# A change to a kernel

A Trainium2 kernel in raw Bass. Each change is traced through the code before it is run; then its result is given, and at the end why.

## The inputs

From the reference program:

~~~python
kernel_name = 'mk_conv_attn_hybrid_d2_conv_nchw512_r2_e1adaa'
~~~

The reference program's inputs, by name, type and shape:

~~~text
x: float32 [4, 256, 32, 32]
L0_conv_wk: float32 [128, 256]
L0_conv_bk: float32 [128]
L0_conv_wv: float32 [128, 256]
L0_conv_bv: float32 [128]
L0_conv_wq: float32 [128, 256]
L0_conv_bq: float32 [128]
L0_conv_wwg: float32 [128, 128]
L0_conv_bn1_g: float32 [128]
L0_conv_bn1_b: float32 [128]
L0_conv_bn1_m: float32 [128]
L0_conv_bn1_v: float32 [128]
L0_conv_wout: float32 [256, 128]
L0_conv_bout: float32 [256]
L0_conv_bn2_g: float32 [256]
L0_conv_bn2_b: float32 [256]
L0_conv_bn2_m: float32 [256]
L0_conv_bn2_v: float32 [256]
L1_attn_w_qkv: float32 [256, 768]
L1_attn_w_out: float32 [256, 256]
L1_attn_b_out: float32 [256]
L1_ffn_Wr: float32 [256, 8]
L1_ffn_W1: float32 [8, 256, 1024]
L1_ffn_b1: float32 [8, 1024]
L1_ffn_W2: float32 [8, 1024, 256]
L1_ffn_b2: float32 [8, 256]
~~~

## The kernel

This version passes the check below. Parts that the changes do not touch are left out, as marked.

~~~python
from contextlib import ExitStack
import concourse.bass as bass
from concourse import mybir
F32 = mybir.dt.float32
F16 = mybir.dt.float16
I32 = mybir.dt.int32
ALU = mybir.AluOpType
ACT = mybir.ActivationFunctionType
X_AXIS = mybir.AxisListType.X
P = 128
B, C, N = 4, 256, 1024
CC = C // P
NT = N // P
HALF = 512
# ... lines 15 to 19 left out
E, HID = 8, 1024
HC = HID // P
TT = 256
TILES = (2 * B * N) // TT + E - 1
REGION = B * N + TT
TABLE = TILES + 1
# ... lines 26 to 32 left out
MAX_AT = [[((st >= 4), int(st < 4 or st >= 12), (st - (4 if 4 <= st < 12 else 12)) % 16 * 2 + n)
           for n in range(2)] for st in range(16)]
ROW_AT = (4, 12)
PROJECT_AT, STATS_AT, SD_AT, RSTD_AT, NORM_AT, HIGH_AT = (0, 4, 7, 8), (6, 13), 13, 14, (14, 15, 16, 17), (16, 18)
TURN_AT, LOGIT_AT, PICK_AT, GATE_AT, RANK_AT = (18, 20, 22, 23), 24, (24, 26, 28, 29), 30, 30
ROW_USES = 48 + 1
# ... lines 39 to 48 stand in the diff
    def sem(name):
        return ctx.enter_context(nc.semaphore(name))
    def scratch(name, shape, dt):
        return nc.dram_tensor(name, shape, dt, kind="Internal").ap()
    q_hi_d, q_lo_d = scratch("q_hi_d", (B * C, N), F16), scratch("q_lo_d", (B * C, N), F16)
    k_hi_d, k_lo_d = scratch("k_hi_d", (B * C, N), F16), scratch("k_lo_d", (B * C, N), F16)
# ... lines 55 to 62 stand in the diff
            return ctx.enter_context(nc.sbuf_tensor(name, shape, dt))
        WB = sb("WB", [P, E, WE], F16)
        WORK = sb("WORK", [P, 17664], F32)
        PP = [ctx.enter_context(nc.psum_tensor(f"PP{i}", [P, 2 * HALF], F32)) for i in range(4)]
        identf = sb("identf", [P, P], F32)
        ident16 = sb("ident16", [P, P], F16)
        below16 = sb("below16", [P, P], F16)
        ones16 = sb("ones16", [P, P], F16)
        onesf = sb("onesf", [P, D], F32)
        wr16 = sb("wr16", [P, CC, 2, E], F16)
        b1c = sb("b1c", [P, E, HC], F32)
        vec = sb("vec", [P, 32], F32)
        small = sb("small", [P, 8, 8], F32)
        bst = sb("bst", [P, NT, 6], F32)
        mv = sb("mv", [P, NT, 2], F32)
        nmax = sb("nmax", [P, NT], F32)
        rsum = sb("rsum", [P, NT], F32)
        rinv = sb("rinv", [P, NT], F32)
        mxp = sb("mxp", [P, 16, 2], F32)
        mx = sb("mx", [P, 2, 16], F32)
# ... lines 83 to 91 stand in the diff
        cum16 = sb("cum16", [P, NT + 1, E], F16)
        pick16 = sb("pick16", [P, NT, E], F16)
        rt = sb("rt", [P, 7, NT, E], F32)
        rs = sb("rs", [P, 6, NT], F32)
        def word_view(a, n):
            return WORK[:, a:a + n]
        o = [0]
        def take(n):
            o[0] += n
            assert o[0] <= 17664
            return word_view(o[0] - n, n)
        X = take(2048).rearrange("p (c n) -> p c n", c=CC)
        QV = take(2048)
        q_sb, v_sb = QV[:, 0:N], QV[:, N:2 * N]
        kT = take(1024)
        PA = take(3072)
        prob = [PA[:, i * N:(i + 1) * N] for i in range(3)]
        y1 = PA[:, 0:N]
        lnT = PA[:, 0:2048].rearrange("p (c n) -> p c n", c=CC)
        tok = take(2048).rearrange("p (t c) -> p t c", t=NT)
        VT = tok
        QS = take(2048)
        ln = QS.rearrange("p (t c) -> p t c", t=NT)
        qs = QS.bitcast(F16).rearrange("p (u s n) -> p u s n", u=2, s=2)
        stage = take(2048).rearrange("p (u n) -> p u n", u=2)
        kTs = take(384).rearrange("p (u o) -> p u o", u=3)
        wqkv_sb = take(1536).rearrange("p (c n) -> p c n", c=CC)
        wqT = take(256).rearrange("p (c n) -> p c n", c=CC)
        wvT = take(256).rearrange("p (c n) -> p c n", c=CC)
        kwT = take(256).rearrange("p (c n) -> p c n", c=CC)
        woT = take(256).rearrange("p (c n) -> p c n", c=CC)
        kb = take(128)
        bob = take(256)
# ... lines 125 to 131 left out
        QP = take(4096).bitcast(F16).rearrange("p (u f h n) -> p u f h n", u=2, f=2, h=GH)
        VV = [take(1024).rearrange("p (j d) -> p j d", j=NT)]
        KP = [None, take(2048).bitcast(F16).rearrange(stacked, h=GH)]
        OS = take(2048).rearrange("p (g n) -> p g n", g=GROUPS)
        t1 = take(2048).rearrange("p (t c) -> p t c", t=NT)
        VV.append(take(1024).rearrange("p (j d) -> p j d", j=NT))
# ... lines 138 to 156 stand in the diff
        thr = TB[:, 32:48]
        seq, seqc = TB[:, 48:88], TB[:, 88:128]
# ... lines 159 to 173 stand in the diff
        ob = [take(1024).rearrange("p (c n) -> p c n", c=CC) for _ in range(2)]
        def parity(before):
            return before % 2 if isinstance(before, int) else ROW_USES - TAIL_USES
        def shared_bank(k):
            return PP[3][:, (k % 2) * HALF:(k % 2 + 1) * HALF]
        def hidden_bank(k):
            return PP[k // 2 % 2][:, (k % 2) * HALF:(k % 2) * HALF + TT]
        def turned_bank(u):
            return PP[3][:, u * HALF:(u + 1) * HALF].bitcast(F16)
        S = {}
        def s(name):
            if name not in S:
                S[name] = sem(name)
            return S[name]
        for name in ("ld_w ld_x0 ld_x1 x_used pool_const pe_prep dve_prep act_prep mv_prep "
                     "q_made v_made k_made q_kept v_kept k_kept sc_made max_kept exp_kept ks_kept "
                     "av_made y1_kept cv_made cv_kept x1_kept tk_made tk_kept_a tk_kept_v stat_kept "
                     "sd_kept ln_kept lnT_made lnT_kept_a lnT_kept_v qk_made qhi_kept qlo_kept vt_made "
                     "vt_kept_a vt_kept_v res0_kept st_res0 st_v st_q0 st_q1 "
                     "ld_stage0 ld_stage1 scaled split_hi split_lo st_last wts_split "
                     "ld_g0 ld_g1 sum_kept rin_kept rstd_kept ld_nm00 ld_nm01 ld_nm10 ld_nm11 st_made e_kept pv_made nrm_kept "
                     "c_made c_kept nm_kept nmT_made nmr_kept ld_wo ld_res0 pr_made stat1_kept "
# ... lines 196 to 203 stand in the diff
        BO, G2, BB2, M2, V2, S2, BE2 = (10 + 2 * i for i in range(7))
        @block.sync
        def _(sp):
            for name in PLACES.split():
                sp.sem_inc(s(name), FREE)
            col = lambda a: a.rearrange("(p o) -> p o", o=1)
            n_w = 0
            for dst, src in ((wq_raw, wq), (wv_raw, wv), (wk_raw, wk),
# ... lines 212 to 214 left out
                             (bob, b_out.rearrange("(o c) -> o c", o=1).broadcast_to((P, C))),
# ... lines 216 to 228 left out
            def load_x(n, c):
                sp.dma_start(X[:, c], xv[bass.ds(n, 1), :, c, :].rearrange("o p n -> p (o n)"))\
                  .then_inc(s(f"ld_x{c}"), 16)
            def load_q(b, g, par):
                for r, src in enumerate((q_hi_d, q_hi_d, q_lo_d)):
                    part = src[bass.ds(b * C + g * P, P), :].rearrange("(h d) (f n) -> d h f n", d=D, f=2)
# ... lines 235 to 237 left out
            def load_k(b, g, par):
                for r, src in enumerate((k_hi_d, k_lo_d, k_hi_d)):
                    part = src[bass.ds(b * C + g * P, P), :].rearrange("(h d) n -> d h n", d=D)
                    sp.dma_start(KP[par][r * D:(r + 1) * D], part).then_inc(s(f"ld_g{par}"), 16)
            def load_v(b, g, par):
                sp.dma_start(VV[par], v_d[bass.ds(b * N, N), g * P:(g + 1) * P]
# ... lines 244 to 248 left out
            def tokens(b, last):
# ... lines 250 to 253 left out
                else:
                    sp.wait_ge(s("x_used"), 2 * B)
                    for name, n in (("st_v", 16), ("st_q0", 64), ("st_q1", 64)):
# ... lines 257 to 260 left out
                sp.dma_start(res0_d[bass.ds(b * N, N), :].rearrange("(t p) c -> p t c", p=P), tok)\
                  .then_inc(s("st_res0"), 16)
                for u in range(4):
                    sp.wait_ge(s("qlo_kept"), FREE + b * 4 + (u + 1))
                    for k in range(2):
                        dst = qk_d[u // 2][k][bass.ds(b * C + (u % 2) * P, P), :]
# ... lines 267 to 272 left out
                sp.dma_start(v_d[bass.ds(b * N, N), :].rearrange("(t p) c -> p t c", p=P), VT)\
# ... lines 274 to 276 left out
            with sp.Fori(0, B - 1) as b:
# ... lines 278 to 280 left out
            sp.wait_ge(s("st_q0"), FREE + 64 * B)
            sp.wait_ge(s("st_q1"), FREE + 64 * B)
# ... lines 283 to 289 left out
            def store_res1(tail, n):
                sp.wait_ge(s("ln1_kept"), n * 4)
                sp.dma_start(res1_d[bass.ds(tail * N, N), :].rearrange("(t p) c -> p t c", p=P), t1)\
                  .then_inc(s("st_res1"), 16)
            def attend(b, first):
                for g in range(GROUPS):
# ... lines 296 to 298 left out
                    else:
# ... lines 300 to 303 left out
                        sp.sem_inc(s("t1_free"), 1)
                        sp.dma_start(t1, res0_d[bass.ds(b * N, N), :].rearrange("(t p) c -> p t c", p=P))\
# ... lines 306 to 310 left out
            with sp.Fori(1, B) as b:
# ... lines 312 to 315 left out
            sp.dma_start(b2b, b2.rearrange("(o e) c -> o e c", o=1).broadcast_to((P, E, C)))\
# ... lines 317 to 328 left out
            for e in range(E):
                r = sp.value_load(zrow[0:1, e:e + 1], min_val=0, max_val=E * REGION - TT)
                sp.dma_start(list_d[bass.ds(r, TT), :].rearrange("(a p) c -> p a c", p=P), zero)\
                  .then_inc(s("st_zero"), 16)
            sp.wait_ge(s("st_zero"), 16 * E)
# ... lines 334 to 359 stand in the diff
                for f in range(2):
                    sp.wait_ge(s("f_out"), FREE + b * 2 + (f + 1))
                    sp.dma_start(ov[bass.ds(b, 1), :, :, f * HALF:(f + 1) * HALF]
                                 .rearrange("o p c n -> p (o c) n"), ob[f]).then_inc(s(f"st_out{f}"), 16)
            sp.wait_ge(s("st_out0"), FREE + 16 * B)
            sp.wait_ge(s("st_out1"), FREE + 16 * B)
        @block.gpsimd
        def _(pool):
            def one_where(m, op, base):
                pool.affine_select(out=m[:, :], in_=m[:, :], compare_op=op, fill=1.0, base=base,
                                   pattern=[[-1, P]], channel_multiplier=1)
# ... lines 371 to 373 left out
            pool.memset(onesf[:, :], 1.0)
            pool.drain()
            one_where(identf, ALU.not_equal, 0)
            one_where(ident16, ALU.not_equal, 0)
            one_where(below16, ALU.is_ge, 0)
# ... lines 379 to 384 stand in the diff
            for e in [E - 2, E - 1] + list(range(E - 2)):
                for c in range(CC):
                    parts.append((e, w1[e].rearrange("(c p) n -> p c n", p=P)[:, c, :], c * HID, CC * HID))
                for c in range(2):
                    src = w2[e].rearrange("(k p) n -> p k n", p=P)[:, c * 4:c * 4 + 4, :]
                    parts.append((e, src, 2 * CC * HID + c * HID, HC * C))
# ... lines 391 to 397 left out
            for i, (e, _, at, gap) in enumerate(parts):
# ... lines 399 to 406 left out
            def normalise(g, f, n):
                out_at = OS[:, g, f * HALF:(f + 1) * HALF]
                pool.wait_ge(s("rin_kept"), n + 1)
                pool.tensor_tensor(out_at, out_at, rin, ALU.mult).then_inc(s("nrm_kept"), 1)
            def tail_low(n):
                for part in range(2):
                    here = slice(part * NT // 2, (part + 1) * NT // 2)
                    pool.wait_ge(s("hi_kept"), n * 2 + (part - 1))
                    pool.tensor_tensor(rows[:, here, 1, :], ln32[:, here], rows[:, here, 0, :], ALU.subtract)\
                        .then_inc(s("rows_kept"), 1)
# ... lines 417 to 427 stand in the diff
            normalise(0, 0, 0)
            normalise(0, 1, 1)
            normalise(1, 0, 2)
            with pool.Fori(1, B) as b:
# ... lines 432 to 436 left out
                scatter(b)
                scattered(b)
            normalise(1, 1, B * 4 - 1)
            for k in range(B * N // TT):
# ... lines 441 to 466 stand in the diff
            act.activation(vec[:, 24:27], vec[:, 24:27], ACT.Sqrt).then_inc(s("act_prep"), 1)
            act.wait_ge(s("dve_prep"), 2)
            def keep_q(n):
                act.wait_ge(s("q_made"), n + 1)
# ... lines 471 to 474 left out
            def split_weights(b, i):
# ... lines 476 to 479 left out
                hi = WB[:, bass.ds(e, 1), at:at + HID].rearrange("p o n -> p (o n)")
                act.activation(hi, w, ACT.Copy, scale=WSCALE)
                act.activation(w, w, ACT.Copy, scale=WSCALE).then_inc(s("split_hi"), 1)
            def tokens(b, last):
# ... lines 484 to 508 left out
                for u in range(4):
# ... lines 510 to 512 left out
                    act.activation(qs[:, u % 2, 0], PP[(u + 2) % 4][:, :], ACT.Copy,
                                   scale=C ** -0.5 if u < 2 else 1.0).then_inc(s("qhi_kept"), 1)
# ... lines 515 to 522 left out
            with act.Fori(0, B - 1) as b:
# ... lines 524 to 535 left out
            def tail_high(part, n):
                act.wait_ge(s("ln1_kept"), n * 4 + (2 * part - 2))
                if part == 0:
                    act.wait_ge(s("listed"), n)
                here = slice(part * NT // 2, (part + 1) * NT // 2)
                act.activation(rows[:, here, 0, :], ln32[:, here], ACT.Copy).then_inc(s("hi_kept"), 1)
            def keep_sums(g, f, n):
                act.wait_ge(s("pv_made"), n * 8 + (FREE + 8))
                act.wait_ge(s("nrm_kept"), FREE + n)
                act.activation(OS[:, g, f * HALF:(f + 1) * HALF], PP[2][:, 0:HALF], ACT.Copy)
                act.activation(rin, PP[2][:, HALF:2 * HALF], ACT.Copy).then_inc(s("sum_kept"), 1)
# ... lines 547 to 569 left out
            with act.Fori(1, B) as b:
# ... lines 571 to 579 left out
            def gelus(t, u, at):
                e = act.value_load(tile_e[0:1, at], min_val=0, max_val=E - 1)
                for k in range(HC):
                    act.wait_ge(s("h_made"), t * HC + (k + 1))
                    act.activation(hid[u][:, k], hidden_bank(k), ACT.Gelu,
                                   bias=b1c[:, bass.ds(e, 1), k], scale=1.0 / WSCALE)\
                       .then_inc(s("h_kept"), 1)
            gelus(0, 0, slice(0, 1))
            with act.Fori(0, (TILES - 1) // 2) as i:
                for u in (1, 0):
                    act.wait_ge(s("hs_kept"), FREE + i * 8 + (0 if u else 4))
                    gelus(i * 2 + (1 if u else 2), u, bass.ds(i * 2 + (1 if u else 2), 1))
            with act.Fori(0, B) as b:
                for f in range(2):
                    act.wait_ge(s("fT_made"), FREE + b * 2 + (f + 1))
                    act.wait_ge(s(f"st_out{f}"), FREE + b * 16)
                    act.activation(ob[f], PP[f][:, :].rearrange("p (c n) -> p c n", c=CC), ACT.Copy)\
                       .then_inc(s("f_out"), 1)
        @block.tensor
        def _(pe):
            def product(dst, pairs, sem_name=None):
                for n, (lhsT, rhs) in enumerate(pairs):
# ... lines 602 to 606 left out
            for c in range(CC):
                cols = slice(c * P, (c + 1) * P)
# ... lines 609 to 618 left out
            def halves(dst, w, src, sem_name):
                for h in range(2):
                    n = slice(h * HALF, (h + 1) * HALF)
                    product(dst[:, n], [(w(c), src[:, c, n]) for c in range(CC)],
                            sem_name if h else None)
            def project_x(n, first):
                for c in range(CC):
                    pe.wait_ge(s(f"ld_x{c}"), n * 16 + 16)
                    for dst, w, name in ((PP[0], wqT, "q_made"), (PP[1], wvT, "v_made")):
                        for h in range(2):
                            here = slice(h * HALF, (h + 1) * HALF)
                            mm = pe.matmul(dst[:, here], w[:, c], X[:, c, here],
# ... lines 631 to 635 left out
                for t in range(NT):
                    at = slice(t * P, (t + 1) * P)
                    product(PP[2][:, at], [(X[:, c, at], kwT[:, c]) for c in range(CC)],
                            "k_made" if t == NT - 1 else None)
            def tokens(b, last):
                def scores(i):
# ... lines 642 to 651 left out
                    for h in range(2):
                        product(PP[i % 3][:, h * HALF:(h + 1) * HALF],
                                [(v_sb[:, i * P:(i + 1) * P], q_sb[:, h * HALF:(h + 1) * HALF])],
                                "sc_made" if h else None)
                def weigh(i):
# ... lines 657 to 660 left out
                    for h in range(2):
                        mm = pe.matmul(PP[3][:, h * HALF:(h + 1) * HALF], kTs[:, i % 3],
                                       prob[i % 3][:, h * HALF:(h + 1) * HALF],
# ... lines 664 to 676 left out
                for c in range(CC):
# ... lines 678 to 684 left out
                    pe.sem_inc(s("x_used"), 1)
# ... lines 686 to 718 left out
            def max_half(n, k, f, par, before):
                h, i = n // 4, n % 4
                pe.matmul(next_bank(before), QP[0:QK_ROWS, par, f, h, i * P:(i + 1) * P],
                          KP[par][0:QK_ROWS, h, k * HALF:(k + 1) * HALF],
# ... lines 723 to 727 left out
            def tail_project(c, before, n):
                bank = next_bank(before)
                pe.wait_ge(s("nrm_kept"), FREE + n * 4 - (1 if c < 2 else 0))
                for t in range(2):
                    tok_at = slice((2 * c + t) * P, (2 * c + t + 1) * P)
                    product(bank[:, t * C:(t + 1) * C], [(OS[:, k, tok_at], wo_sb[:, k]) for k in range(CC)],
                            "c_made" if t else None)
            def tail_turn(c, before, n):
                bank = next_bank(before).bitcast(F16)
                pe.wait_ge(s("rows_kept"), n * 2 - (1 if c < 2 else 0))
                for t in range(2):
                    for q in range(4):
                        mm = pe.transpose(bank[:, (4 * t + q) * P:(4 * t + q + 1) * P],
                                          rows[:, 2 * c + t, q // 2, (q % 2) * P:(q % 2 + 1) * P], ident16[:, :])
# ... lines 742 to 755 left out
            def attend(b, first):
                before = ROW_USES if first else b * (2 * GROUP_USES + TAIL_USES) + (ROW_USES - TAIL_USES)
                uses[0] = 0
                def weigh_heads(g, st):
                    par, f, j = g % 2, st // 8, st % 8
                    pe.wait_ge(s("e_kept"), b * 64 + (g * 32 + st * 2 + 2))
                    if j == 0:
                        pe.wait_ge(s("sum_kept"), b * 4 + (FREE + g * 2 + f))
                    for h in range(GH):
                        pe.matmul(PP[2][h * D:(h + 1) * D, 0:HALF], VV[par][:, j, h * D:(h + 1) * D],
                                  PR[:, st % 2, h], start=(j == 0), stop=(j == 7))
                def sum_heads(st):
                    for h in range(GH):
                        mm = pe.matmul(PP[2][h * D:(h + 1) * D, HALF:2 * HALF], onesf[:, :],
                                       PR[:, st % 2, h], start=(st % 8 == 0), stop=(st % 8 == 7))
                    mm.then_inc(s("pv_made"), 1)
                for g in range(GROUPS):
                    for st in range(16):
# ... lines 774 to 778 left out
                        more, mf, _ = MAX_AT[st][0]
                        mg = (g + more) % 2
                        halves = [(n, k) for _, _, n in MAX_AT[st] for k in range(2)]
                        for pr in range(2):
                            if not (first and g + st == 0):
                                pe.wait_ge(s("e_kept"), b * 64 + (g * 32 + st * 2 + pr - 1))
                            for h in (2 * pr, 2 * pr + 1):
                                mm = pe.matmul(PP[pr][:, (h % 2) * HALF:(h % 2 + 1) * HALF],
# ... lines 787 to 821 left out
            pe.wait_ge(s("kone_kept"), 2)
            attend(0, True)
            with pe.Fori(1, B) as b:
                attend(b, False)
            pe.wait_ge(s("e_kept"), B * 64)
            for lhsT, at in ((VV[1][:, 7], 0), (None, HALF)):
                for h in range(GH):
                    mm = pe.matmul(PP[2][h * D:(h + 1) * D, at:at + HALF],
                                   onesf[:, :] if lhsT is None else lhsT[:, h * D:(h + 1) * D],
# ... lines 831 to 844 left out
            def expert(at):
                return pe.value_load(tile_e[0:1, at], min_val=0, max_val=E - 1)
            def weights(e, off, n):
                return WB[:, bass.ds(e, 1), off:off + n].rearrange("p o n -> p (o n)")
            def turn(t, u, n_load):
# ... lines 850 to 852 left out
                for q in range(4):
                    for a in range(2):
                        at = q * TT + a * P
                        mm = pe.transpose(turned_bank(u)[:, at:at + P],
                                          xs[u][:, a, q // 2, (q % 2) * P:(q % 2 + 1) * P], ident16[:, :])
# ... lines 858 to 867 left out
            def second(t, u, e):
                pe.wait_ge(s("hs_kept"), FREE + t * 4 + 4)
                for a in range(2):
                    product(PP[2][:, u * HALF + a * C:u * HALF + (a + 1) * C],
                            [(hs[u][:, d, k, a * P:(a + 1) * P], weights(e, 2 * CC * HID + (w * HC + k) * C, C))
                             for w, d in MEET for k in range(HC)], "y_made" if a else None)
            turn(0, 0, 16)
            first(0, 0, expert(slice(0, 1)))
            turn(1, 1, 16)
            with pe.Fori(0, (TILES - 1) // 2) as i:
                e0 = expert(bass.ds(i * 2, 1))
                e1 = expert(bass.ds(i * 2 + 1, 1))
                e2 = expert(bass.ds(i * 2 + 2, 1))
                first(i * 2 + 1, 1, e1)
                turn(i * 2 + 2, 0, i * 16 + 32)
                pe.wait_ge(s("y_kept"), FREE + i * 2)
                second(i * 2, 0, e0)
                first(i * 2 + 2, 0, e2)
                turn(i * 2 + 3, 1, i * 16 + 32)
                pe.wait_ge(s("y_kept"), FREE + i * 2)
                second(i * 2 + 1, 1, e1)
            pe.wait_ge(s("y_kept"), FREE + TILES - 2)
            second(TILES - 1, 0, expert(slice(TILES - 1, TILES)))
            with pe.Fori(0, B) as b:
                for f in range(2):
                    pe.wait_ge(s("f_kept"), FREE + b * 2 + (f + 1))
                    pe.wait_ge(s("f_out"), FREE + b * 2)
                    for c in range(CC):
                        for t in range(4):
                            mm = pe.transpose(PP[f][:, c * HALF + t * P:c * HALF + (t + 1) * P],
                                              tf[f][:, t, c * P:(c + 1) * P], identf[:, :])
                    mm.then_inc(s("fT_made"), 1)
        @block.vector
        def _(dve):
            def per_tile(a):
                return a.unsqueeze(2).broadcast_to((P, a.shape[1], E))
            def per_expert(a, n):
                return a.unsqueeze(1).broadcast_to((P, n, E))
            dve.wait_ge(s("pe_prep"), 1)
            dve.wait_ge(s("ld_w"), 16 * LOADS)
# ... lines 908 to 913 stand in the diff
            dve.tensor_scalar(vec[:, 25:27], vec[:, V2:V2 + 2], EPS, None, ALU.add)
            dve.tensor_scalar(wr16[:, :, 0, :], wr_raw, WSCALE, None, ALU.mult)
            dve.memset(cum16[:, 0, :], 0.0)
            dve.drain()
            dve.scalar_tensor_tensor(out=wr16[:, :, 1, :], in0=wr_raw, scalar=WSCALE, in1=wr16[:, :, 0, :],
                                     op0=ALU.mult, op1=ALU.subtract).then_inc(s("dve_prep"), 1)
# ... lines 920 to 922 left out
            dve.tensor_tensor(vec[:, S1:S1 + 1], vec[:, 27:28], vec[:, G1:G1 + 1], ALU.mult)
            dve.tensor_tensor(vec[:, S2:S2 + 2], vec[:, 28:30], vec[:, G2:G2 + 2], ALU.mult)
            dve.tensor_tensor(vec[:, BO:BO + 2], vec[:, BO:BO + 2], vec[:, M2:M2 + 2], ALU.subtract)
            dve.drain()
            dve.tensor_tensor(vec[:, M1:M1 + 1], vec[:, M1:M1 + 1], vec[:, S1:S1 + 1], ALU.mult)
            dve.tensor_tensor(vec[:, BO:BO + 2], vec[:, BO:BO + 2], vec[:, S2:S2 + 2], ALU.mult)
            dve.drain()
            dve.tensor_tensor(vec[:, BE1:BE1 + 1], vec[:, BB1:BB1 + 1], vec[:, M1:M1 + 1], ALU.subtract)
            dve.tensor_tensor(vec[:, BE2:BE2 + 2], vec[:, BO:BO + 2], vec[:, BB2:BB2 + 2], ALU.add)
# ... lines 932 to 935 left out
            dve.sem_inc(s("dve_prep"), 1)
# ... lines 937 to 941 left out
            def deviations(out_sem):
# ... lines 943 to 945 left out
                dve.tensor_scalar(small[:, 1], mv[:, :, 1], EPS, None, ALU.add).then_inc(s(out_sem), 1)
# ... lines 947 to 953 left out
            def keep_k(n):
                dve.wait_ge(s("k_made"), n + 1)
                dve.tensor_tensor(kT.rearrange("p (t o) -> p t o", t=NT), PP[2][:, :]
                                  .rearrange("p (t o) -> p t o", t=NT),
                                  kb.unsqueeze(1).broadcast_to((P, NT, P)), ALU.add).then_inc(s("k_kept"), 1)
            def tokens(b, last):
                def scale_keys(i):
# ... lines 961 to 965 left out
                    dve.tensor_scalar(kTs[:, i % 3], kT[:, i * P:(i + 1) * P], rinv[:, i:i + 1], None,
                                      ALU.mult).then_inc(s("ks_kept"), 1)
                for i in range(NT):
                    dve.wait_ge(s("sc_made"), b * NT + (i + 1))
                    dve.tensor_reduce(nmax[:, i:i + 1], PP[i % 3][:, :], X_AXIS, ALU.max, negate=True)\
# ... lines 971 to 975 left out
                for h in range(2):
                    n = slice(h * HALF, (h + 1) * HALF)
                    dve.tensor_scalar(y1[:, n], PP[3][:, n], vec[:, S1:S1 + 1], vec[:, BE1:BE1 + 1],
                                      ALU.mult, ALU.add).then_inc(s("y1_kept"), 1)
                for c in range(CC):
                    dve.wait_ge(s("cv_made"), b * 2 + (c + 1))
                    dve.scalar_tensor_tensor(out=X[:, c], in0=PP[c][:, :], scalar=vec[:, S2 + c:S2 + c + 1],
                                             in1=X[:, c], op0=ALU.mult, op1=ALU.add).then_inc(s("cv_kept"), 1)
# ... lines 984 to 993 left out
                dve.wait_ge(s("st_q0"), FREE + b * 64)
                dve.wait_ge(s("st_q1"), FREE + b * 64)
                for t in range(NT):
                    dve.tensor_scalar(ln[:, t], tok[:, t], mv[:, t, 0:1], small[:, 3, t:t + 1],
                                      ALU.subtract, ALU.mult).then_inc(s("ln_kept"), 1)
# ... lines 999 to 1003 left out
                dve.tensor_tensor(tok, tok, bob.unsqueeze(1).broadcast_to((P, NT, C)), ALU.add)\
                   .then_inc(s("res0_kept"), 1)
                for u in range(4):
                    dve.wait_ge(s("qhi_kept"), FREE + b * 4 + (u + 1))
                    dve.scalar_tensor_tensor(out=qs[:, u % 2, 1], in0=PP[(u + 2) % 4][:, :],
                                             scalar=C ** -0.5 if u < 2 else 1.0, in1=qs[:, u % 2, 0],
                                             op0=ALU.mult, op1=ALU.subtract).then_inc(s("qlo_kept"), 1)
# ... lines 1011 to 1015 left out
            with dve.Fori(0, B - 1) as b:
                tokens(b, False)
            tokens(B - 1, True)
            for name, n in (("st_v", 16), ("st_q0", 64), ("st_q1", 64), ("st_res0", 16)):
                dve.wait_ge(s(name), FREE + n * B)
            dve.wait_ge(s("split_lo"), 32)
            for par in range(2):
                dve.memset(KP[par][QK_ROWS:QK_ROWS + 1], MSCALE).then_inc(s("kone_kept"), 1)
# ... lines 1024 to 1029 left out
            def reduce_half(n, k, before):
                dve.tensor_reduce(mxp[:, n, k:k + 1], bank_made(before), X_AXIS, ALU.max)\
                   .then_inc(s("c_kept"), 1)
            def join_halves(f):
                dve.drain()
                dve.tensor_reduce(mx[:, f], mxp[:, :, :], X_AXIS, ALU.max, negate=True)
                dve.drain()
                dve.tensor_scalar(mx[:, f], mx[:, f], 1.0 / MSCALE, None, ALU.mult).then_inc(s("nm_kept"), 1)
            def keep_row(before, moved, n):
# ... lines 1039 to 1043 left out
                dve.sem_inc(s("nmr_kept"), 1)
            logit, oh1, oh2, val, rest, rk, tmp = [rt[:, i] for i in range(7)]
            def tail_project(c, before, n):
# ... lines 1047 to 1049 left out
                dve.tensor_tensor(t1[:, 2 * c:2 * c + 2], bank.rearrange("p (t c) -> p t c", t=2),
                                  t1[:, 2 * c:2 * c + 2], ALU.add).then_inc(s("c_kept"), 1)
            def tail_rstd(n):
# ... lines 1053 to 1055 left out
                dve.scalar_tensor_tensor(out=small[:, 4], in0=mv[:, :, 0], scalar=-1.0, in1=small[:, 3],
                                         op0=ALU.mult, op1=ALU.mult).then_inc(s("rstd_kept"), 1)
            def tail_turn(c, before):
                dve.tensor_copy(lnr[:, 2 * c:2 * c + 2], bank_made(before).bitcast(F16)
                                .rearrange("p (t s n) -> p t s n", t=2, s=4)).then_inc(s("c_kept"), 1)
            def tail_logits(before):
# ... lines 1062 to 1064 left out
                dve.tensor_tensor(logit, bank[:, :, 0], tmp, ALU.add).then_inc(s("c_kept"), 1)
            def largest(src, top):
                dve.drain()
                dve.tensor_reduce(top, src, X_AXIS, ALU.max)
# ... lines 1069 to 1071 left out
                dve.tensor_tensor(val, val, per_expert(w8[:, :], NT), ALU.mult)
            def mark(one_hot):
                dve.drain()
                dve.tensor_reduce(rs[:, 3], val, X_AXIS, ALU.max)
                dve.drain()
                dve.tensor_tensor(one_hot, per_expert(w8[:, :], NT), per_tile(rs[:, 3]), ALU.is_equal)
                dve.drain()
            def tail_pick(part):
                if part == 0:
                    largest(logit, rs[:, 0])
                elif part == 1:
                    mark(oh1)
                    dve.scalar_tensor_tensor(out=rest, in0=oh1, scalar=-BIG, in1=logit, op0=ALU.mult, op1=ALU.add)
                elif part == 2:
                    largest(rest, rs[:, 1])
                else:
                    mark(oh2)
                    dve.tensor_tensor(rs[:, 2], rs[:, 1], rs[:, 0], ALU.subtract)
                    dve.tensor_tensor(pick16[:, :, :], oh1, oh2, ALU.add)
                    dve.drain()
                    for t in range(NT):
                        dve.tensor_tensor(cum16[:, t + 1], cum16[:, t], pick16[:, t], ALU.add)
                        dve.drain()
# ... lines 1095 to 1102 stand in the diff
                dve.reciprocal(rs[:, 4], rs[:, 3])
                dve.drain()
                dve.tensor_copy(gate1[:, here], rs[:, 4])
                dve.tensor_tensor(gate2[:, here], rs[:, 4], rs[:, 2], ALU.mult)
                bank = bank_made(before)
                dve.tensor_copy(rk, bank[:, 0:NT * E].rearrange("p (t e) -> p t e", e=E)).then_inc(s("c_kept"), 1)
# ... lines 1109 to 1115 stand in the diff
                dve.drain()
                dve.tensor_reduce(rs[:, 0], tmp, X_AXIS, ALU.add)
# ... lines 1118 to 1123 stand in the diff
                if part == 0:
                    dve.wait_ge(s("sum_kept"), FREE + (n + 1))
                here = slice(part * P, (part + 1) * P)
                op = dve.reciprocal(rin[:, here], rin[:, here])
                if part == 3:
                    op.then_inc(s("rin_kept"), 1)
            def attend(b, first):
                before = ROW_USES if first else b * (2 * GROUP_USES + TAIL_USES) + (ROW_USES - TAIL_USES)
                uses[0] = 0
                for g in range(GROUPS):
                    for st in range(16):
                        f, j = st // 8, st % 8
                        halves = [(n, k) for _, _, n in MAX_AT[st] for k in range(2)]
# ... lines 1137 to 1169 left out
            with dve.Fori(1, B) as b:
# ... lines 1171 to 1187 left out
            dve.sem_inc(s("phase_b"), 1)
# ... lines 1189 to 1192 left out
            dve.tensor_copy(seqc, seq.bitcast(I32))
            dve.drain()
            over = cmp[:, 0:B * N // TT]
            dve.tensor_tensor(over, per_expert(cnt, B * N // TT), per_tile(thr), ALU.is_gt)
            dve.tensor_tensor(zrowf, cnt, ebase[:, :], ALU.add)
            dve.drain()
            dve.tensor_reduce(lists, over.rearrange("p k e -> p e k"), X_AXIS, ALU.add)
            dve.tensor_copy(zrow, zrowf)
            dve.drain()
            dve.tensor_tensor_scan(incl, one8, lists, 0.0, ALU.mult, ALU.add)
            dve.drain()
            dve.tensor_tensor(start, incl, lists, ALU.subtract)
            dve.tensor_scalar(seq, incl[:, E - 1:E].broadcast_to((P, TABLE)), -1.0, None, ALU.add)
# ... lines 1206 to 1208 left out
            dve.tensor_tensor(cmp, per_expert(incl, TABLE), per_tile(seqc), ALU.is_le)
            dve.drain()
            dve.tensor_reduce(te, cmp, X_AXIS, ALU.add)
            dve.drain()
            dve.tensor_tensor(cmp, cmp, per_expert(lists, TABLE), ALU.mult)
            dve.drain()
            dve.tensor_reduce(tk, cmp, X_AXIS, ALU.add)
# ... lines 1216 to 1218 left out
            dve.drain()
            dve.tensor_scalar(tk, tk, float(TT), None, ALU.mult)
            dve.drain()
            dve.scalar_tensor_tensor(out=tk, in0=te, scalar=float(REGION), in1=tk, op0=ALU.mult, op1=ALU.add)
            dve.drain()
# ... lines 1224 to 1241 stand in the diff
            def split_hidden(t, u):
                for j in range(HC // 2):
                    dve.wait_ge(s("h_kept"), t * HC + (2 * j + 2))
                    k = slice(2 * j, 2 * j + 2)
                    dve.tensor_copy(hs[u][:, 0, k], hid[u][:, k])
# ... lines 1247 to 1256 stand in the diff
                    op0=ALU.mult, op1=ALU.add).then_inc(s("y_kept"), 1)
# ... lines 1258 to 1284 stand in the diff
                            last = dve.scalar_tensor_tensor(
                                out=tf[f][:, t], in0=yg[f][:, k, t], scalar=rs[:, k, 4 * f + t:4 * f + t + 1],
                                in1=tf[f][:, t], op0=ALU.mult, op1=ALU.add)
                        if k == 0:
                            dve.drain()
                    last.then_inc(s("f_kept"), 1)
# ... lines 1291 to 1297 left out
def kernel(**inputs):
# ... lines 1299 to 1308 left out
    for i, (shape, dtype) in enumerate(_OUTS):
# ... lines 1310 to 1314 left out
~~~

## The check

Each version is built for the chip and then run in the instruction-level simulator with its race detector on. The run must end, and the outputs must be finite and agree with the reference within bounds. A version can fail by a data race, a semaphore race, a deadlock, NaN or inf, wrong values, a read of memory that it has not written, or a refusal by the build. The simulator fills memory that was never written with NaN and refuses most reads of bytes that still belong to an earlier tile.

## Change 1, to the kernel above

~~~diff
--- before.py
+++ after.py
@@ -39,10 +39,11 @@
 INVERT_AT = (1, 2, 3, 5)
 GROUP_USES = 2 * (32 + 1)
 TAIL_USES = 4 + 4 + 2
+ROW = 2 * C + 4
 FREE = 1
 PLACES = ("tk_made st_res1 pv_made fT_made st_v st_res0 rT_kept_v listed "
           "hs_kept st_out0 st_out1 f_kept qhi_kept qlo_kept vt_kept_a vt_kept_v idx_kept "
-          "nrm_kept sum_kept y_kept f_out st_q0 st_q1 y_made st_y0 st_y1")
+          "nrm_kept sum_kept y_kept f_out st_q0 st_q1 y_made y_out")
 def hybrid_block(nc, x, wk, bk, wv, bv, wq, bq, wwg, bn1_g, bn1_b, bn1_m, bn1_v, wout, bout,
                  bn2_g, bn2_b, bn2_m, bn2_v, w_qkv, w_out, b_out, wr, w1, b1, w2, b2, out):
     ctx = ExitStack()
@@ -55,8 +56,8 @@
     v_d = scratch("v_d", (B * N, C), F32)
     res0_d = scratch("res0_d", (B * N, C), F32)
     res1_d = scratch("res1_d", (B * N, C), F32)
-    list_d = scratch("list_d", (E * REGION, 2 * C), F16)
-    y_d = scratch("y_d", (TILES * TT, C), F32)
+    list_d = scratch("list_d", (E * REGION, ROW), F16)
+    y_d = scratch("y_d", (2 * B * N + 1, C), F32)
     late_d = scratch("late_d", (P, 2 * WE), F16)
     with ctx:
         def sb(name, shape, dt):
@@ -83,9 +84,10 @@
         nmr = sb("nmr", [16, P], F16)
         w8 = sb("w8", [P, E], F32)
         ebase = sb("ebase", [P, E], F32)
-        pick1 = sb("pick1", [P, B * NT, E], F32)
-        pick2 = sb("pick2", [P, B * NT, E], F32)
-        rank = sb("rank", [P, B * NT, E], F32)
+        toki = sb("toki", [P, B * NT], I32)
+        tokf = sb("tokf", [P, B * NT], F32)
+        placef = sb("placef", [P, 2, 2], F32)
+        place = sb("place", [P, 2, 2], I32)
         gate1 = sb("gate1", [P, B * NT], F32)
         gate2 = sb("gate2", [P, B * NT], F32)
         idx = sb("idx", [P, 2, NT], I32)
@@ -138,19 +140,27 @@
         KP[0] = take(2048).bitcast(F16).rearrange(stacked, h=GH)
         rin = take(512)
         wo_sb = take(512).rearrange("p (c n) -> p c n", c=CC)
-        rows = take(2048).bitcast(F16).rearrange("p (t s c) -> p t s c", t=NT, s=2)
+        ROWS = take(NT * ROW // 2)
+        whole_rows = ROWS.bitcast(F16).rearrange("p (t n) -> p t n", t=NT)
+        rows = whole_rows[:, :, 0:2 * C].rearrange("p t (s c) -> p t s c", s=2)
+        row_place = ROWS.rearrange("p (t n) -> p t n", t=NT)[:, :, C:C + 2]
         LATEW = WB[:, E - 2:E, :].rearrange("p e n -> p (e n)")
         PR = WB[:, E - 1].bitcast(F32).rearrange("p (u h n) -> p u h n", u=2, h=GH)
         ln32 = WB[:, E - 2, 0:4096].bitcast(F32).rearrange("p (t c) -> p t c", t=NT)
         lnr = WB[:, E - 2, 4096:8192].rearrange("p (t s n) -> p t s n", t=NT, s=4)
         o[0] = 0
-        xs = [take(512).bitcast(F16).rearrange("p (a s c) -> p a s c", a=2, s=2) for _ in range(2)]
+        XS = [take(ROW) for _ in range(2)]
+        whole_xs = [a.bitcast(F16).rearrange("p (a n) -> p a n", a=2) for a in XS]
+        xs = [a[:, :, 0:2 * C].rearrange("p a (s c) -> p a s c", s=2) for a in whole_xs]
+        xs_place = [a.rearrange("p (a n) -> p a n", a=2)[:, :, C:C + 2] for a in XS]
         xT = [take(512).bitcast(F16).rearrange("p (s n) -> p s n", s=4) for _ in range(2)]
         hid = [take(2048).rearrange("p (k n) -> p k n", k=HC) for _ in range(2)]
         hs = [take(2048).bitcast(F16).rearrange("p (s k n) -> p s k n", s=2, k=HC) for _ in range(2)]
         ysb = [take(512).rearrange("p (a c) -> p a c", a=2) for _ in range(2)]
         b2b = take(2048).rearrange("p (e c) -> p e c", e=E)
-        zero = take(512).bitcast(F16).rearrange("p (a c) -> p a c", a=2)
+        ZERO = take(ROW)
+        zero = ZERO.bitcast(F16).rearrange("p (a n) -> p a n", a=2)
+        zero_place = ZERO.rearrange("p (a n) -> p a n", a=2)[:, :, C:C + 1]
         TB = take(1408)
         cnt, lists = TB[:, 0:8], TB[:, 8:16]
         incl, start = TB[:, 16:24], TB[:, 24:32]
@@ -159,15 +169,10 @@
         te, tk = TB[:, 128:168], TB[:, 168:208]
         one8 = TB[:, 208:216]
         cmp = TB[:, 256:256 + TABLE * E].rearrange("p (s e) -> p s e", s=TABLE)
-        big = TB[:, 640:640 + 256].rearrange("p (t e) -> p t e", e=E)
-        big2 = TB[:, 896:896 + 256].rearrange("p (t e) -> p t e", e=E)
         tile_e = TB[:, 1152:1152 + TABLE].bitcast(I32)
         tile_row = TB[:, 1192:1192 + TABLE].bitcast(I32)
         zrow = TB[:, 1232:1240].bitcast(I32)
         zrowf = TB[:, 1240:1248]
-        slot = TB[:, 1248:1312].bitcast(I32).rearrange("p (k t) -> p k t", k=2)
-        slotf = TB[:, 1312:1376].rearrange("p (k t) -> p k t", k=2)
-        slot_now = TB[:, 1376:1392].bitcast(I32).rearrange("p (k t) -> p k t", k=2)
         o[0] = 0
         yg = [take(2048).rearrange("p (k t c) -> p k t c", k=2, t=4) for _ in range(2)]
         tf = [take(1024).rearrange("p (t c) -> p t c", t=4) for _ in range(2)]
@@ -196,8 +201,8 @@
                      "sd1_kept ln1_kept hi_kept rows_kept rT_made rT_kept_a rT_kept_v lg_made pick_kept "
                      "gexp_kept rk_made idx_kept st_list st_res1 phase_b cnt_made table_kept zero_kept "
                      "ld_last ld_b2 st_zero ld_xs0 ld_xs1 xT_made xT_kept h_made h_kept hs_kept "
-                     "y_made y_kept st_y0 st_y1 slot_kept idx_now ld_y0 ld_y1 ld_t0 ld_t1 f_kept "
-                     "fT_made f_out st_out0 st_out1 kone_kept scatter_on gather_on listed t1_free").split():
+                     "y_made y_kept st_y0 st_y1 places_kept y_out tile_on ld_y0 ld_y1 ld_t0 ld_t1 f_kept "
+                     "fT_made f_out st_out0 st_out1 kone_kept scatter_on second_on listed t1_free").split():
             s(name)
         block = ctx.enter_context(nc.Block())
         BQ, BV, BK, G1, BB1, M1, V1, S1, BE1 = range(9)
@@ -334,26 +339,23 @@
             sp.wait_ge(s("st_list"), 16 * 2 * NT * B)
             def load_rows(t, u, n_before):
                 r = sp.value_load(tile_row[0:1, t], min_val=0, max_val=E * REGION - TT)
-                sp.dma_start(xs[u], list_d[bass.ds(r, TT), :].rearrange("(a p) (s c) -> p a s c", p=P, s=2))\
+                sp.dma_start(whole_xs[u], list_d[bass.ds(r, TT), :].rearrange("(a p) n -> p a n", p=P))\
                   .then_inc(s(f"ld_xs{u}"), 16)
             load_rows(slice(0, 1), 0, 0)
             load_rows(slice(1, 2), 1, 0)
             with sp.Fori(0, (TILES - 1) // 2) as i:
                 for u in range(2):
                     sp.wait_ge(s("xT_made"), i * 2 + (u + 1))
-                    if u == 0:
-                        load_rows(bass.ds(i * 2 + 2, 1), u, None)
-                    else:
-                        load_rows(bass.ds(i * 2 + 3, 1), u, None)
-                    sp.wait_ge(s("y_kept"), FREE + i * 2 + (u + 1))
-                    sp.dma_start(y_d[bass.ds(i * (2 * TT) + u * TT, TT), :]
-                                 .rearrange("(a p) c -> p a c", p=P), ysb[u]).then_inc(s(f"st_y{u}"), 16)
-            sp.wait_ge(s("y_kept"), FREE + TILES)
-            sp.dma_start(y_d[(TILES - 1) * TT:TILES * TT, :].rearrange("(a p) c -> p a c", p=P), ysb[0])\
-              .then_inc(s("st_y0"), 16)
+                    sp.wait_ge(s("places_kept"), i * 2 + (u + 1))
+                    load_rows(bass.ds(i * 2 + (u + 2), 1), u, None)
             ov = out.rearrange("b (c p) h w -> b p c (h w)", p=P)
+            sp.wait_ge(s("y_out"), FREE + TILES)
             with sp.Fori(0, B) as b:
                 for f in range(2):
+                    sp.wait_ge(s("f_kept"), FREE + b * 2)
+                    for k in range(2):
+                        sp.dma_start(yg[f][:, k], y_d[bass.ds(b * N + (k * B * N + f * HALF), HALF), :]
+                                     .rearrange("(t p) c -> p t c", p=P)).then_inc(s(f"ld_y{f}"), 16)
                     sp.wait_ge(s("fT_made"), FREE + b * 2)
                     sp.dma_start(tf[f], res1_d[bass.ds(b * N + f * HALF, HALF), :]
                                  .rearrange("(t p) c -> p t c", p=P)).then_inc(s(f"ld_t{f}"), 16)
@@ -379,6 +381,7 @@
             for e in range(E):
                 pool.memset(w8[:, e:e + 1], float(E - e))
                 pool.memset(ebase[:, e:e + 1], float(REGION * e))
+            pool.iota(toki[:, :], pattern=[[P, B * NT]], base=0, channel_multiplier=1)
             pool.drain()
             pool.sem_inc(s("pool_const"), 1)
             parts = []
@@ -417,11 +420,16 @@
             def scatter(n):
                 pool.wait_ge(s("idx_kept"), FREE + n)
                 pool.sem_inc(s("scatter_on"), 1)
-                for t in range(NT):
-                    for k in range(2):
+                for k in range(2):
+                    if k:
+                        pool.wait_ge(s("st_list"), n * (16 * 2 * NT) - 16 * NT)
+                        pool.sem_inc(s("second_on"), 1)
+                    pool.memset(row_place[:, :, 1:2], float(k * B * N))
+                    pool.drain()
+                    for t in range(NT):
                         pool.indirect_dma_start(
                             list_d[:, :], bass.IndirectOffsetOnAxis(ap=idx[:, k, t:t + 1], axis=0),
-                            rows[:, t].rearrange("p s c -> p (s c)"), None).then_inc(s("st_list"), 16)
+                            whole_rows[:, t], None).then_inc(s("st_list"), 16)
             def scattered(n):
                 pool.wait_ge(s("st_list"), n * (16 * 2 * NT))
                 pool.sem_inc(s("listed"), 1)
@@ -441,26 +449,27 @@
                 pool.memset(thr[:, k:k + 1], float(TT * k))
             pool.iota(seq.bitcast(I32), pattern=[[1, TABLE]], base=0, channel_multiplier=0)
             pool.memset(one8, 1.0)
-            pool.memset(zero, 0.0)
+            pool.memset(ZERO, 0.0)
+            pool.drain()
+            pool.memset(zero_place, float(2 * B * N))
             pool.drain()
             pool.sem_inc(s("zero_kept"), 1)
             tail_low(B)
             scatter(B)
             scattered(B)
-            pool.wait_ge(s("slot_kept"), 1)
-            pool.wait_ge(s("st_y0"), FREE + 16 * ((TILES + 1) // 2))
-            pool.wait_ge(s("st_y1"), FREE + 16 * (TILES // 2))
-            with pool.Fori(0, B) as b:
-                pool.wait_ge(s("idx_now"), b + 1)
-                for f in range(2):
-                    pool.wait_ge(s("f_kept"), FREE + b * 2)
-                    pool.sem_inc(s("gather_on"), 1)
-                    for t in range(4):
-                        for k in range(2):
-                            pool.indirect_dma_start(
-                                yg[f][:, k, t], None, y_d[:, :],
-                                bass.IndirectOffsetOnAxis(ap=slot_now[:, k, 4 * f + t:4 * f + t + 1], axis=0))\
-                                .then_inc(s(f"ld_y{f}"), 16)
+            def store_output(t, u, n):
+                pool.wait_ge(s("y_kept"), FREE + t + 1)
+                pool.sem_inc(s("tile_on"), 1)
+                for a in range(2):
+                    pool.indirect_dma_start(
+                        y_d[:, :], bass.IndirectOffsetOnAxis(ap=place[:, u, a:a + 1], axis=0),
+                        ysb[u][:, a], None).then_inc(s(f"st_y{u}"), 16)
+                pool.wait_ge(s(f"st_y{u}"), n)
+                pool.sem_inc(s("y_out"), 1)
+            with pool.Fori(0, (TILES - 1) // 2) as i:
+                for u in range(2):
+                    store_output(i * 2 + u, u, i * 32 + 32)
+            store_output(TILES - 1, 0, 32 * ((TILES + 1) // 2))
         @block.scalar
         def _(act):
             act.wait_ge(s("dve_prep"), 1)
@@ -908,6 +917,7 @@
             for dst, at in ((wqT, 0), (wvT, 256), (woT, 512)):
                 dve.tensor_copy(dst, PP[0][:, at:at + 256].rearrange("p (c n) -> p c n", c=CC))
             dve.tensor_copy(b1c[:, :, :], PP[0][:, 896:896 + E * HC].rearrange("p (e k) -> p e k", e=E))
+            dve.tensor_copy(tokf[:, :], toki[:, :])
             dve.tensor_copy(wwgT, PP[0][:, 768:896])
             dve.tensor_scalar(bkr, identf[:, :], 0.0, vec[:, BK:BK + 1], ALU.mult, ALU.add)
             dve.tensor_scalar(vec[:, 24:25], vec[:, V1:V1 + 1], EPS, None, ALU.add)
@@ -1095,8 +1105,6 @@
                     dve.sem_inc(s("pick_kept"), 1)
             def tail_places(before, tail, n):
                 here = bass.ds(tail * NT, NT)
-                dve.tensor_copy(pick1[:, here, :], oh1)
-                dve.tensor_copy(pick2[:, here, :], oh2)
                 dve.wait_ge(s("gexp_kept"), n)
                 dve.tensor_scalar(rs[:, 3], rs[:, 2], 1.0, None, ALU.add)
                 dve.drain()
@@ -1109,7 +1117,6 @@
                 dve.tensor_copy(cum16[:, 0], cum16[:, NT])
                 dve.drain()
                 dve.tensor_tensor(val, rk, per_expert(ebase[:, :], NT), ALU.add)
-                dve.tensor_copy(rank[:, here, :], rk)
                 dve.drain()
                 dve.tensor_tensor(tmp, val, oh1, ALU.mult)
                 dve.tensor_tensor(rest, val, oh2, ALU.mult)
@@ -1118,6 +1125,7 @@
                 dve.tensor_reduce(rs[:, 1], rest, X_AXIS, ALU.add)
                 dve.drain()
                 dve.wait_ge(s("listed"), n)
+                dve.tensor_copy(row_place[:, :, 0], tokf[:, here])
                 dve.tensor_copy(idx[:, :, :], rs[:, 0:2]).then_inc(s("idx_kept"), 1)
                 dve.drain()
             def invert_sums(part, n):
@@ -1224,18 +1232,6 @@
             dve.tensor_copy(tile_row, tk)
             dve.drain()
             dve.sem_inc(s("table_kept"), 1)
-            dve.tensor_scalar(start, start, float(TT), None, ALU.mult)
-            dve.drain()
-            dve.tensor_tensor(big, rank[:, :, :], per_expert(start, B * NT), ALU.add)
-            dve.drain()
-            for k, pick in enumerate((pick1, pick2)):
-                dve.tensor_tensor(big2, big, pick[:, :, :], ALU.mult)
-                dve.drain()
-                dve.tensor_reduce(slotf[:, k], big2, X_AXIS, ALU.add)
-                dve.drain()
-            dve.tensor_copy(slot, slotf)
-            dve.drain()
-            dve.sem_inc(s("slot_kept"), 1)
             def keep_turned(t, u):
                 dve.wait_ge(s("xT_made"), t + 1)
                 dve.tensor_copy(xT[u].rearrange("p s n -> p (s n)"), turned_bank(u)).then_inc(s("xT_kept"), 1)
@@ -1247,10 +1243,14 @@
                     dve.drain()
                     dve.tensor_tensor(hs[u][:, 1, k], hid[u][:, k], hs[u][:, 0, k], ALU.subtract)\
                        .then_inc(s("hs_kept"), 1)
-            def keep_output(t, u, n_store, e):
+            def keep_places(u):
+                dve.tensor_tensor(placef[:, u], xs_place[u][:, :, 0], xs_place[u][:, :, 1], ALU.add)\
+                   .then_inc(s("places_kept"), 1)
+            def keep_output(t, u, e):
                 dve.wait_ge(s("y_made"), FREE + t + 1)
-                if n_store is not None:
-                    dve.wait_ge(s(f"st_y{u}"), FREE + n_store)
+                dve.wait_ge(s("y_out"), FREE + t)
+                dve.tensor_copy(place[:, u], placef[:, u])
+                dve.drain()
                 dve.scalar_tensor_tensor(
                     out=ysb[u], in0=PP[2][:, u * HALF:(u + 1) * HALF].rearrange("p (a c) -> p a c", a=2),
                     scalar=1.0 / WSCALE, in1=b2b[:, bass.ds(e, 1), :].broadcast_to((P, 2, C)),
@@ -1258,27 +1258,30 @@
             def expert(at):
                 return dve.value_load(tile_e[0:1, at], min_val=0, max_val=E - 1)
             keep_turned(0, 0)
+            keep_places(0)
             split_hidden(0, 0)
             keep_turned(1, 1)
+            keep_places(1)
             with dve.Fori(0, (TILES - 1) // 2) as i:
                 e0 = expert(bass.ds(i * 2, 1))
                 e1 = expert(bass.ds(i * 2 + 1, 1))
                 dve.wait_ge(s("y_made"), FREE + i * 2)
                 split_hidden(i * 2 + 1, 1)
                 keep_turned(i * 2 + 2, 0)
-                keep_output(i * 2, 0, i * 16, e0)
+                keep_output(i * 2, 0, e0)
+                keep_places(0)
                 dve.wait_ge(s("y_made"), FREE + i * 2 + 1)
                 split_hidden(i * 2 + 2, 0)
                 keep_turned(i * 2 + 3, 1)
-                keep_output(i * 2 + 1, 1, i * 16, e1)
-            keep_output(TILES - 1, 0, 16 * (TILES // 2), expert(slice(TILES - 1, TILES)))
+                keep_output(i * 2 + 1, 1, e1)
+                keep_places(1)
+            keep_output(TILES - 1, 0, expert(slice(TILES - 1, TILES)))
             with dve.Fori(0, B) as b:
-                dve.tensor_copy(slot_now, slot[:, :, bass.ds(b * NT, NT)]).then_inc(s("idx_now"), 1)
                 dve.tensor_copy(rs[:, 0], gate1[:, bass.ds(b * NT, NT)])
                 dve.tensor_copy(rs[:, 1], gate2[:, bass.ds(b * NT, NT)])
                 dve.drain()
                 for f in range(2):
-                    dve.wait_ge(s(f"ld_y{f}"), b * 128 + 128)
+                    dve.wait_ge(s(f"ld_y{f}"), b * 32 + 32)
                     dve.wait_ge(s(f"ld_t{f}"), b * 16 + 16)
                     for k in range(2):
                         for t in range(4):
~~~

### Trace

**Step 1, the diff in order.**
- Constants: `ROW = 516` fp16. `PLACES` loses `st_y0 st_y1` and gains `y_out`.
- DRAM: `list_d` rows grow to 516. `y_d` becomes 8193 rows.
- SBUF: adds `toki`, `tokf`, `placef`, `place`; drops `pick1`, `pick2`, `rank`.
- WORK: `ROWS` 2064 words, `XS` 2x516, `ZERO` 516; the slot views go.
- Semaphores: adds `places_kept`, `y_out`, `tile_on`, `second_on`; drops `slot_kept`, `idx_now`, `gather_on`.
- SP: whole-row loads wait on `places_kept`; `y_d` stores go; plain `yg` loads come in.
- Pool: `iota`, two-pass scatter, `zero_place`, `store_output` replacing the gathers.
- DVE: `tokf` copy, `row_place` write, `keep_places`, new `keep_output`, `ld_y` count of 32 per batch.

**Step 2, space.** The first layout sums to exactly 17664 words (`bob` ends there). The second, if it starts at 0 (the reset is in left-out lines), is 15360 up to `wo_sb`, plus 2064 = 17424, below 17664. `ROWS` now covers `bob` words 17408 to 17424. `bob` is last read by DVE in `tokens`; the overlapping words of `rows` are written only in the tails, after DVE's `rstd_kept`, so that overlap is ordered. Third layout: 1032, 2056, 6152, 10248, 11272, 13320, 13836, and TB ends at 15244. `ZERO` (13320 to 13836), `thr`, `seq` and `one8` (up to 14052) stay inside KP[0] (12288 to 14336), as their old addresses did. `ysb[1]` now reaches 8 words into VV[1], which PE last reads long before the first `y_made`.

**Step 3, views.** A row has 258 words, of which 0..255 are data. `row_place` takes words 256 and 257, and `xs_place` takes the same two per token. `zero_place` sets word 256 to 8192 after `memset(ZERO, 0.0)` and a drain, so word 257 is 0 and the sum is 8192. Could the fp32 words look like fp16 NaN during the DMA? Integers up to 8192 have low halves such as 0xF000, whose exponent field is not all ones, and high halves near 0x4580. All are finite.

**Step 4, token numbers.** `iota` gives 128*t + p over 32 columns, matching `(t p)` in `res1_d`. It precedes the drain before `pool_const`. The DVE copy follows `wait_ge(s("pe_prep"), 1)`; its neighbour `bkr` reads `identf`, another Pool constant, there. PE's own wait on `pool_const` is in left-out lines. `tokf` is read much later, after drains.

**Step 5, scatter.** For n=1, `listed` is 1 (FREE), so DVE writes word 256 and raises `idx_kept` to 2, which Pool awaits. Pool writes 0 to word 257, drains and issues 8 DMAs, making `st_list` 128. The second pass waits for 1*256-128 = 128, so the first pass has landed before the memset to 4096. For n=4 that wait is 896, equal to 3*256+128. DVE's next write waits for `listed`, raised after all 256 of that round. The skill page on DMA says only the full increment means the data landed; every wait here uses full totals.

**Step 6, list contents.** Zero rows cover cnt..cnt+255 of each region, so every padding row of a partial last tile has been written with place 8192. The clipped table makes surplus tiles repeat the last real one: equal values are rewritten in a later tile. Each token has one k=0 and one k=1 entry, so rows 0..8191 of `y_d` are all written.

**Step 7, tile loads.** TILES is 39 and the loop runs 19 trips. DVE's prologue brings `places_kept` to 2. SP trip 0 needs 1 and 2; trip 1 needs 3 and 4, made in DVE trip 0; trip 18 needs 37 and 38, made by the end of trip 17. Its loads are tiles 38 and 39, within TABLE=40. `keep_places` follows `keep_turned`, whose `xT_made` comes after PE's wait on `ld_xs`, so the row is present. The reload waits for both readers.

**Step 8, placef.** In trip i, `keep_output` copies `placef[:, 0]` for tile 2i and drains, and then `keep_places(0)` overwrites it with tile 2i+2. Before the next use `split_hidden` drains. The last call uses `placef[:, 0]` from trip 18, tile 38. This is right.

**Step 9, output chain.** Tile 0: `y_out` 1 lets DVE write `place` and `ysb`; `y_kept` reaches 2; Pool issues two DMAs, waits `st_y0` 32, and raises `y_out` to 2. Tile 1 needs 2. Tile 38 needs 39, with `st_y0` at 19*32+32 = 640 = 32*20. SP waits for 40 = FREE+39. `place` and `ysb` are thus never overwritten under a DMA. Pool needs only `y_kept`, and PE's waits on `y_kept` precede only later tiles, so no cycle forms.

**Step 10, same rows in two DMAs.** Do the two halves of one tile collide? Live rows are distinct. If padding exceeds 128 rows, both `a=0` and `a=1` name row 8192 with no wait between them, and the skill page on DMA gives no order between DMAs on one queue. The page also warns that repeated indices inside one scatter leave one writer's data. Row 8192 is never read: SP's largest row is 3*1024+4096+512+511 = 8191. Values cannot suffer. Whether the race detector resolves data-dependent rows is not shown. Whole-tensor treatment would flag the eight unordered scatters into `list_d`, so it is either exempt or row-exact. This remains the open risk.

**Step 11, final phase.** `yg[f]` loads wait for `y_out` 40, which follows all uses of xs, hid and hs, `keep_places(1)` for tile 39 included. For b=1 they wait for `f_kept` 3, both halves of b=0. Two DMAs give 32 per batch, and DVE waits b*32+32. Rows b*1024 + k*4096 + f*512 match `yg[f][:, k, t]`, and k matches `gate1` and `gate2`. The removed `idx_now` and `slot_kept` waits guarded only removed buffers.

**Step 12, legality.** Pool touches SBUF only. Offsets are int32 [128,1]. A DVE fp32 to int32 copy is used elsewhere. Net semaphore growth is one.

**Step 13, weighing.** Values, counts and reuse all close. The riskiest new access is the `y_d` scatter: `pool.wait_ge(s(f"st_y{u}"), n)` before `y_out` closes it for every live row, leaving only the unordered writes to the unread spare row 8192. The forecast is a pass, with a data race as the main alternative.

Verdict before the run: it passes the check (chance of passing: 73 in 100).

### Result

The version failed with a data race.

~~~text
RaceCondition: Single-core race (core 0)
WRITE(y_d) without proper synchronization with prior op WRITE(y_d) that updates st_y0 to 80, but this WRITE only waited on st_y0 >= 64. Both are SDMA packets (numbered per (queue, engine) ring, over the whole run, in the order their producers registered them): prior is packets on SWDGE queue 0 (qPoolDynamic) engines 2,3,4,5,6,7,8,9,10,11,12,13,14,15 (#105 on engine 0); current is packets on SWDGE queue 0 (qPoolDynamic) engines 0,1,2,3,4,5,6,7,8,9,10,11,12,13,14,15 (#106 on engine 0): the two DMAs spray these bytes over their engines differently (or the simulator does not know which engine move [cut]
Prior Instruction I-1010 :  PL DMACopy out=[dt.float32@y_d_set:[[256, 8193], [1, 256]]] in=[dt.float32@WORK_set+10248:[[17664, 128], [1, 256]], dt.int32@place_set:[[4, 128], [1, 1]], R[Pool_last_index_1008]] queue=qPoolDynamic mode=Copy oob_is_err=True cce_op=AluOpType.bypass single_packet=False ant_dge_precooked=False  update:S[st_y0]+=16
Current Instruction I-1013 :  PL DMACopy out=[dt.float32@y_d_set:[[256, 8193], [1, 256]]] in=[dt.float32@WORK_set+10504:[[17664, 128], [1, 256]], dt.int32@place_set+1:[[4, 128], [1, 1]], R[Pool_last_index_1011]] queue=qPoolDynamic mode=Copy oob_is_err=True cce_op=AluOpType.bypass single_packet=False ant_dge_precooked=False  update:S[st_y0]+=16
~~~

## Trying a fix

Step 10 found this: spare row 8192 of `y_d` is named by both halves. Here the `a=0` scatter takes `st_y0` from 64 to 80 (tile 4), and the `a=1` scatter waited only for 64. The repair needs a full-count wait between the halves, inside `store_output`.

~~~diff
--- before.py
+++ after.py
@@ -462,4 +462,7 @@
                 pool.sem_inc(s("tile_on"), 1)
                 for a in range(2):
+                    if a:
+                        pool.wait_ge(s(f"st_y{u}"), n - 16)
+                        pool.sem_inc(s("tile_on"), 1)
                     pool.indirect_dma_start(
                         y_d[:, :], bass.IndirectOffsetOnAxis(ap=place[:, u, a:a + 1], axis=0),
~~~

For tile 4, `n` is 96, so the second scatter now waits for 80, the total that the first one completes. The wait to `n` already separates tiles. No increment can overtake the new count, since Pool issues the second half only after it, and nothing waits on `tile_on`. Repeated spare rows inside one scatter remain, but the first half passed with them. A fault later in the run is the main risk. Chance of passing: 86 in 100.

The patched version passed the check.

The run confirms that a full-count wait between the two halves removes the race; the patched version was not run on a chip. It adds more order than needed: in all 39 tiles the second scatter waits for the first to land, although live rows are distinct. The overlap of the halves is given up. Giving each padding row its own spare place, at `zero_place` and `y_d`, would instead remove the collision. The patch leaves the repeats of row 8192 inside one scatter, which this check accepted.

## Why change 1 failed

For this check, two DMAs that write the same bytes must be ordered, whether or not the bytes are read; the Trainium skill's page on DMA says that one queue does not order them. Before the change each tile was stored by one plain DMA into its own rows, `y_d[bass.ds(i * (2 * TT) + u * TT, TT), :]`, so no two stores met.

On a chip (not run) only unread bytes would differ, as the final loads stop at row 8191. Only the checker objects.

The trace in hindsight. Step 10 reached the exact pair and condition: "both `a=0` and `a=1` name row 8192 with no wait between them". It then weighed whether values could suffer, although an unordered write pair fails the check even when nobody reads the row.

Its own remark about `list_d` leaned the other way. A checker that accepts the eight unordered scatters of distinct rows there may well be comparing actual rows, and such a checker flags two writes of row 8192. The alternative, that scatters are exempt, was left standing without support, and the first run refuted it. The message names no row, but live rows are distinct, so row 8192 is the only one that the pair can share; the pairs of tiles 0 and 2, on the same semaphore, drew no report.

How likely the condition is was not asked. Eight experts each end in a tile whose padding depends on a count, so more than 128 padding rows in at least one was to be expected. Step 13 then called the unordered spare-row writes a residue and forecast a pass.

Step 9 holds, including 640 for the last `st_y0` wait: tiles were already kept apart, and the patched version needed a wait only inside a tile.

To carry over. When a change sends padding rows to one dummy destination through several scatters in flight, check whether two of them can name that row. An unread destination protects the values, but this race detector still rejects the unordered writes.
